# First full version of a DLRM tower: gathered embeddings, a two-layer CIN folded into third-moment matmuls, and a three-layer top MLP, in raw Bass with hand-placed semaphores and shared SBUF regions

A Trainium2 kernel in raw Bass, reviewed for correctness before it was run.

## The reference

~~~python
import numpy as np
import jax
import jax.numpy as jnp
def _softmax(x, axis=-1):
    return jax.nn.softmax(x, axis=axis)
def _gelu(x):
    return jax.nn.gelu(x, approximate=True)
def _silu(x):
    return jax.nn.silu(x)
def _sigmoid(x):
    return jax.nn.sigmoid(x)
def _layernorm(x, axis=-1, eps=1e-05):
    m = jnp.mean(x, axis=axis, keepdims=True)
    v = jnp.var(x, axis=axis, keepdims=True)
    return (x - m) / jnp.sqrt(v + eps)
def _scatter_add(tgt, idx, src, axis=0):
    return tgt.at[idx].add(src)
def _segment_sum(src, seg, n):
    return jax.ops.segment_sum(src, seg, n)
kernel_name = 'mk_dlrm_tower_d1_rec_r8_67a9bd'
def setup_inputs(seed: int=0):
    np.random.seed(seed)
    _w = jnp.asarray
    def _rec_inputs():
        import jax
        import jax.numpy as jnp
        _tk = jax.random.key(seed)
        dense_ctx = jax.random.normal(jax.random.fold_in(_tk, 190), (512, 16), jnp.float32)
        ids = jnp.stack([jax.random.randint(jax.random.fold_in(_tk, 200 + f), (512,), 0, v, jnp.int32) for f, v in enumerate([1250, 1000, 12500, 12500, 125000, 1000, 125000, 12500, 125000, 1000, 1250, 12500, 12500, 1000, 1000, 125000, 125000, 1250, 125000, 1000, 12500, 1250, 12500, 12500, 1250, 1000])], axis=1)
        tbl_0 = 0.05 * jax.random.normal(jax.random.fold_in(_tk, 500 + 0), (1250, 32), jnp.float32)
        tbl_1 = 0.05 * jax.random.normal(jax.random.fold_in(_tk, 500 + 1), (1000, 32), jnp.float32)
        tbl_2 = 0.05 * jax.random.normal(jax.random.fold_in(_tk, 500 + 2), (12500, 32), jnp.float32)
        tbl_3 = 0.05 * jax.random.normal(jax.random.fold_in(_tk, 500 + 3), (12500, 32), jnp.float32)
        tbl_4 = 0.05 * jax.random.normal(jax.random.fold_in(_tk, 500 + 4), (125000, 32), jnp.float32)
        tbl_5 = 0.05 * jax.random.normal(jax.random.fold_in(_tk, 500 + 5), (1000, 32), jnp.float32)
        tbl_6 = 0.05 * jax.random.normal(jax.random.fold_in(_tk, 500 + 6), (125000, 32), jnp.float32)
        tbl_7 = 0.05 * jax.random.normal(jax.random.fold_in(_tk, 500 + 7), (12500, 32), jnp.float32)
        tbl_8 = 0.05 * jax.random.normal(jax.random.fold_in(_tk, 500 + 8), (125000, 32), jnp.float32)
        tbl_9 = 0.05 * jax.random.normal(jax.random.fold_in(_tk, 500 + 9), (1000, 32), jnp.float32)
        tbl_10 = 0.05 * jax.random.normal(jax.random.fold_in(_tk, 500 + 10), (1250, 32), jnp.float32)
        tbl_11 = 0.05 * jax.random.normal(jax.random.fold_in(_tk, 500 + 11), (12500, 32), jnp.float32)
        tbl_12 = 0.05 * jax.random.normal(jax.random.fold_in(_tk, 500 + 12), (12500, 32), jnp.float32)
        tbl_13 = 0.05 * jax.random.normal(jax.random.fold_in(_tk, 500 + 13), (1000, 32), jnp.float32)
        tbl_14 = 0.05 * jax.random.normal(jax.random.fold_in(_tk, 500 + 14), (1000, 32), jnp.float32)
        tbl_15 = 0.05 * jax.random.normal(jax.random.fold_in(_tk, 500 + 15), (125000, 32), jnp.float32)
        tbl_16 = 0.05 * jax.random.normal(jax.random.fold_in(_tk, 500 + 16), (125000, 32), jnp.float32)
        tbl_17 = 0.05 * jax.random.normal(jax.random.fold_in(_tk, 500 + 17), (1250, 32), jnp.float32)
        tbl_18 = 0.05 * jax.random.normal(jax.random.fold_in(_tk, 500 + 18), (125000, 32), jnp.float32)
        tbl_19 = 0.05 * jax.random.normal(jax.random.fold_in(_tk, 500 + 19), (1000, 32), jnp.float32)
        tbl_20 = 0.05 * jax.random.normal(jax.random.fold_in(_tk, 500 + 20), (12500, 32), jnp.float32)
        tbl_21 = 0.05 * jax.random.normal(jax.random.fold_in(_tk, 500 + 21), (1250, 32), jnp.float32)
        tbl_22 = 0.05 * jax.random.normal(jax.random.fold_in(_tk, 500 + 22), (12500, 32), jnp.float32)
        tbl_23 = 0.05 * jax.random.normal(jax.random.fold_in(_tk, 500 + 23), (12500, 32), jnp.float32)
        tbl_24 = 0.05 * jax.random.normal(jax.random.fold_in(_tk, 500 + 24), (1250, 32), jnp.float32)
        tbl_25 = 0.05 * jax.random.normal(jax.random.fold_in(_tk, 500 + 25), (1000, 32), jnp.float32)
        _rk = jax.random.fold_in(_tk, 7)
        W_top1 = 0.0606339 * jax.random.normal(jax.random.fold_in(_tk, 801), (272, 512), jnp.float32)
        W_top2 = 0.0441942 * jax.random.normal(jax.random.fold_in(_tk, 802), (512, 256), jnp.float32)
        W_top3 = 0.0625 * jax.random.normal(jax.random.fold_in(_tk, 803), (256, 1), jnp.float32)
        b_top1 = jnp.zeros((512,), jnp.float32)
        b_top2 = jnp.zeros((256,), jnp.float32)
        return (dense_ctx, ids, tbl_0, tbl_1, tbl_2, tbl_3, tbl_4, tbl_5, tbl_6, tbl_7, tbl_8, tbl_9, tbl_10, tbl_11, tbl_12, tbl_13, tbl_14, tbl_15, tbl_16, tbl_17, tbl_18, tbl_19, tbl_20, tbl_21, tbl_22, tbl_23, tbl_24, tbl_25, W_top1, b_top1, W_top2, b_top2, W_top3)
    dense_ctx, ids, tbl_0, tbl_1, tbl_2, tbl_3, tbl_4, tbl_5, tbl_6, tbl_7, tbl_8, tbl_9, tbl_10, tbl_11, tbl_12, tbl_13, tbl_14, tbl_15, tbl_16, tbl_17, tbl_18, tbl_19, tbl_20, tbl_21, tbl_22, tbl_23, tbl_24, tbl_25, W_top1, b_top1, W_top2, b_top2, W_top3 = _rec_inputs()
    def _L0_rec_setup():
        import jax, jax.numpy as jnp
        import numpy as np
        M_FIELDS = 26
        H1 = 128
        H2 = 128
        BATCH = 256
        EMB_K = 32
        def _cin_layer(x_prev, x0, W, b):
            return jnp.einsum('bik,bjk,hij->bhk', x_prev, x0, W) + b[None, :, None]
        key = jax.random.key(seed)
        k0, k1, k2, k3, k4 = jax.random.split(key, 5)
        inputs = jax.random.normal(k0, (BATCH, M_FIELDS, EMB_K), dtype=jnp.float32)
        W1 = jax.random.normal(k1, (H1, M_FIELDS, M_FIELDS), dtype=jnp.float32) * 0.05
        b1 = jax.random.normal(k2, (H1,), dtype=jnp.float32) * 0.05
        W2 = jax.random.normal(k3, (H2, H1, M_FIELDS), dtype=jnp.float32) * 0.05
        b2 = jax.random.normal(k4, (H2,), dtype=jnp.float32) * 0.05
        return {'inputs': inputs, 'W1': W1, 'b1': b1, 'W2': W2, 'b2': b2}
    _L0_rec_all = _L0_rec_setup()
    _L0_rec_in = {k: v for k, v in _L0_rec_all.items() if k in ('W1', 'b1', 'W2', 'b2')}
    del _L0_rec_all
    return {'dense_ctx': dense_ctx, 'ids': ids, 'tbl_0': tbl_0, 'tbl_1': tbl_1, 'tbl_2': tbl_2, 'tbl_3': tbl_3, 'tbl_4': tbl_4, 'tbl_5': tbl_5, 'tbl_6': tbl_6, 'tbl_7': tbl_7, 'tbl_8': tbl_8, 'tbl_9': tbl_9, 'tbl_10': tbl_10, 'tbl_11': tbl_11, 'tbl_12': tbl_12, 'tbl_13': tbl_13, 'tbl_14': tbl_14, 'tbl_15': tbl_15, 'tbl_16': tbl_16, 'tbl_17': tbl_17, 'tbl_18': tbl_18, 'tbl_19': tbl_19, 'tbl_20': tbl_20, 'tbl_21': tbl_21, 'tbl_22': tbl_22, 'tbl_23': tbl_23, 'tbl_24': tbl_24, 'tbl_25': tbl_25, 'W_top1': W_top1, 'b_top1': b_top1, 'W_top2': W_top2, 'b_top2': b_top2, 'W_top3': W_top3, 'L0_rec_W1': _L0_rec_in['W1'], 'L0_rec_b1': _L0_rec_in['b1'], 'L0_rec_W2': _L0_rec_in['W2'], 'L0_rec_b2': _L0_rec_in['b2']}
def reference(dense_ctx, ids, tbl_0, tbl_1, tbl_2, tbl_3, tbl_4, tbl_5, tbl_6, tbl_7, tbl_8, tbl_9, tbl_10, tbl_11, tbl_12, tbl_13, tbl_14, tbl_15, tbl_16, tbl_17, tbl_18, tbl_19, tbl_20, tbl_21, tbl_22, tbl_23, tbl_24, tbl_25, W_top1, b_top1, W_top2, b_top2, W_top3, L0_rec_W1, L0_rec_b1, L0_rec_W2, L0_rec_b2):
    import jax
    import jax.numpy as jnp
    def _L0_rec_ref(inputs, W1, b1, W2, b2):
        import jax, jax.numpy as jnp
        import numpy as np
        M_FIELDS = 26
        H1 = 128
        H2 = 128
        BATCH = 256
        EMB_K = 32
        def _cin_layer(x_prev, x0, W, b):
            return jnp.einsum('bik,bjk,hij->bhk', x_prev, x0, W) + b[None, :, None]
        x1 = _cin_layer(inputs, inputs, W1, b1)
        x2 = _cin_layer(x1, inputs, W2, b2)
        res = jnp.concatenate([x1, x2], axis=1)
        return jnp.sum(res, axis=-1)
    e = jnp.stack([tbl_0[ids[:, 0]], tbl_1[ids[:, 1]], tbl_2[ids[:, 2]], tbl_3[ids[:, 3]], tbl_4[ids[:, 4]], tbl_5[ids[:, 5]], tbl_6[ids[:, 6]], tbl_7[ids[:, 7]], tbl_8[ids[:, 8]], tbl_9[ids[:, 9]], tbl_10[ids[:, 10]], tbl_11[ids[:, 11]], tbl_12[ids[:, 12]], tbl_13[ids[:, 13]], tbl_14[ids[:, 14]], tbl_15[ids[:, 15]], tbl_16[ids[:, 16]], tbl_17[ids[:, 17]], tbl_18[ids[:, 18]], tbl_19[ids[:, 19]], tbl_20[ids[:, 20]], tbl_21[ids[:, 21]], tbl_22[ids[:, 22]], tbl_23[ids[:, 23]], tbl_24[ids[:, 24]], tbl_25[ids[:, 25]]], axis=1)
    z = _L0_rec_ref(e, L0_rec_W1, L0_rec_b1, L0_rec_W2, L0_rec_b2)
    z = z.reshape(z.shape[0], -1)
    h = jnp.concatenate([z, dense_ctx], axis=1)
    h = jnp.maximum(h @ W_top1 + b_top1, 0.0)
    h = jnp.maximum(h @ W_top2 + b_top2, 0.0)
    y = h @ W_top3
    return y
_drawn_inputs = setup_inputs
def setup_inputs(seed=0):
    import zlib
    import numpy as np
    out = dict(_drawn_inputs(seed))
    spreads = {'b_top1': (0.0, 2.0), 'b_top2': (0.0, 0.8)}
    factors = {'tbl_0': 8.0,
     'tbl_1': 8.0,
     'tbl_2': 8.0,
     'tbl_3': 8.0,
     'tbl_4': 8.0,
     'tbl_5': 8.0,
     'tbl_6': 8.0,
     'tbl_7': 8.0,
     'tbl_8': 8.0,
     'tbl_9': 8.0,
     'tbl_10': 8.0,
     'tbl_11': 8.0,
     'tbl_12': 8.0,
     'tbl_13': 8.0,
     'tbl_14': 8.0,
     'tbl_15': 8.0,
     'tbl_16': 8.0,
     'tbl_17': 8.0,
     'tbl_18': 8.0,
     'tbl_19': 8.0,
     'tbl_20': 8.0,
     'tbl_21': 7.843,
     'tbl_22': 8.0,
     'tbl_23': 8.0,
     'tbl_24': 8.0,
     'tbl_25': 8.0,
     'L0_rec_W1': 7.989,
     'L0_rec_W2': 4.2,
     'dense_ctx': 5.94}
    for name, (base, spread) in spreads.items():
        noise = np.random.default_rng([zlib.crc32(name.encode()), seed]).standard_normal(out[name].shape)
        drawn = base * np.exp(spread * noise) if base else spread * noise
        out[name] = jnp.asarray(drawn.astype(out[name].dtype))
    for name, factor in factors.items():
        out[name] = (out[name] * factor).astype(out[name].dtype)
    return out
~~~

## The kernel

A first version; none has passed the check yet.

The kernel computes the whole tower in fp32 by turning the two CIN layers into pair moments. Embeddings are gathered, transposed in 32x32 blocks and multiplied into within-half field pairs. Block-diagonal matmuls then give every pair-times-field sum over the embedding axis. `W1` and `W2` are contracted once into `D`, whose cross-half terms are folded onto within-half pairs and transposed into `VA` and `VB`, so each batch tile needs only short matmul chains before the top MLP. Setup, four batch tiles and the MLP are pipelined over the five engines, and the large setup matrix shares the `late` region with buffers needed only afterwards.

~~~python
import concourse.bass as bass
from concourse import mybir
from contextlib import ExitStack
def dlrm_cin_tower(nc, x, out):
    fp32 = mybir.dt.float32
    i32 = mybir.dt.int32
    ALU = mybir.AluOpType
    ACT = mybir.ActivationFunctionType
    P = 128
    B, F = x["ids"].shape
    K = x["tbl_0"].shape[1]
    H = x["L0_rec_W1"].shape[0]
    DC = x["dense_ctx"].shape[1]
    O1 = x["W_top2"].shape[0]
    O2 = x["W_top3"].shape[0]
    T = B // P
    Q = P // K
    NG = P // Q
    HF = F // 2
    OFF = HF * (HF - 1) // 2
    NP = HF + OFF
    ONE = NP
    EF = NP + 1
    MA = EF + F
    PB = MA
    NS = MA + NP
    DB = NP + 1
    DX = DB + NP
    ND = DX + HF * HF
    GP = 4
    NB = NG // GP
    RING = 4
    JG = -(-F // 4)
    W_AT_ONCE = 4
    C1, C2 = O1 // P, O2 // P
    def off(y):
        return HF + y * (y - 1) // 2
    ctx = ExitStack()
    with ctx:
        def sb(name, shape, dt=fp32):
            return ctx.enter_context(nc.sbuf_tensor(name, shape, dt))
        def sem(name):
            return ctx.enter_context(nc.semaphore(name))
        idx = sb("idx", [P, T, F], i32)
        E = sb("E", [P, T, F, K])
        late = sb("late", [P, NS * NG + 2 * JG * P + 2 * (2 + C1 + C2) * P])
        taken = [0]
        def part(n):
            taken[0] += n * P
            return late[:, taken[0] - n * P:taken[0]].rearrange("p (n b) -> p n b", b=P)
        D = late[:, 0:F * ND].rearrange("p (j n) -> p j n", n=ND)
        PT1 = late[:, 0:NS * NG].rearrange("p (s g) -> p s g", g=NG)
        taken[0] = NS * NG
        PT = [sb("PT0", [P, NS, NG]), PT1]
        BD = [sb(f"BD{i}", [P, NG, Q * F]) for i in range(2)]
        CA = [sb(f"CA{i}", [P, F, P]) for i in range(2)]
        CB = [sb(f"CB{i}", [P, F, P]) for i in range(2)]
        G4 = [part(JG) for i in range(2)]
        w1 = sb("w1", [H, F, F])
        w2 = CA[1][:, :, :].rearrange("p a b -> p (a b)").rearrange("p (m j) -> p m j", j=F)
        w2T = CB[1]
        S = sb("S", [H, ND])
        VA = sb("VA", [NP + 1, F, H])
        VB = sb("VB", [NP, F, H])
        W1G = sb("W1G", [4 * F, JG, H])
        ident = sb("ident", [P, P])
        wt1 = sb("wt1", [P, 2, O1])
        wt1d = sb("wt1d", [DC, O1])
        wt2 = sb("wt2", [P, C1, O2])
        wt3 = sb("wt3", [P, C2])
        bt1 = sb("bt1", [P, C1])
        bt2 = sb("bt2", [P, C2])
        b12 = sb("b12", [P, 2])
        b12k = sb("b12k", [P, 2])
        dn = sb("dn", [P, T, DC])
        dT = sb("dT", [DC, T, P])
        z = [part(2) for i in range(2)]
        h1 = [part(C1) for i in range(2)]
        h2 = [part(C2) for i in range(2)]
        y = sb("y", [1, T, P])
        bank = [ctx.enter_context(nc.psum_tensor(f"bank{i}", [P, 512], fp32)) for i in range(8)]
        ids_in, w1_in, w2_in, b12_in, b1_in = sem("ids_in"), sem("w1_in"), sem("w2_in"), sem("b12_in"), sem("b1_in")
        top_in, dn_in = sem("top_in"), sem("dn_in")
        gathered = [sem(f"gathered{t}") for t in range(T)]
        ident_zero, ident_ok = sem("ident_zero"), sem("ident_ok")
        s_ready = sem("s_ready")
        bd_zero = sem("bd_zero")
        prep_ps = sem("prep_ps")
        prep_sb = sem("prep_sb")
        sym_ok = sem("sym_ok")
        chain = sem("chain")
        e_ok = sem("e_ok")
        bd_ok = sem("bd_ok")
        pair_ok = sem("pair_ok")
        c_ps = sem("c_ps")
        c_sb = sem("c_sb")
        g_in = [sem(f"g_in{i}") for i in range(2)]
        f_done = sem("f_done")
        z_ok = sem("z_ok")
        l1_ps, l1_ok = sem("l1_ps"), sem("l1_ok")
        l2_ps, l2_ok = sem("l2_ps"), sem("l2_ok")
        l3_ps, y_ok, y_out = sem("l3_ps"), sem("y_ok"), sem("y_out")
        prep = ([("w2T", j) for j in range(0, F, W_AT_ONCE)] + [("d", 0)] + [("D", j) for j in range(F)]
                + [("w1", s) for s in range(0, JG, W_AT_ONCE)])
        prep_late = [("VA", j) for j in range(0, F, W_AT_ONCE)] + [("VB", j) for j in range(0, F, W_AT_ONCE)]
        N_W2T = -(-F // W_AT_ONCE)
        UNITS = 2 * NB
        def prep_bank(n):
            return bank[4 + n % RING]
        def g_rows(s):
            return min(4, F - 4 * s)
        block = ctx.enter_context(nc.Block())
        @block.sync
        def _(sp):
            sp.dma_start(idx[:, :, :], x["ids"].rearrange("(t p) f -> p t f", p=P)).then_inc(ids_in, 16)
            sp.dma_start(w2[:, :, :], x["L0_rec_W2"][:, :, :]).then_inc(w2_in, 16)
            sp.dma_start(w1[:, :, :], x["L0_rec_W1"][:, :, :]).then_inc(w1_in, 16)
            b1c = x["L0_rec_b1"].rearrange("(h o) -> h o", o=1)
            b2c = x["L0_rec_b2"].rearrange("(h o) -> h o", o=1)
            sp.dma_start(S[:, NP:NP + 1], b1c).then_inc(b1_in, 16)
            sp.dma_start(b12[:, 0:1], b1c).then_inc(b12_in, 16)
            sp.dma_start(b12[:, 1:2], b2c).then_inc(b12_in, 16)
            sp.dma_start(dn[:, :, :], x["dense_ctx"].rearrange("(t p) c -> p t c", p=P)).then_inc(dn_in, 16)
            sp.dma_start(wt1[:, :, :], x["W_top1"][0:2 * P, :].rearrange("(c p) o -> p c o", p=P)).then_inc(top_in, 16)
            sp.dma_start(wt1d[:, :], x["W_top1"][2 * P:, :]).then_inc(top_in, 16)
            sp.dma_start(wt2[:, :, :], x["W_top2"].rearrange("(p c) o -> p c o", c=C1)).then_inc(top_in, 16)
            sp.dma_start(wt3[:, :], x["W_top3"].rearrange("(p c) o -> p (c o)", c=C2)).then_inc(top_in, 16)
            sp.dma_start(bt1[:, :], x["b_top1"].rearrange("(p c) -> p c", c=C1)).then_inc(top_in, 16)
            sp.dma_start(bt2[:, :], x["b_top2"].rearrange("(p c) -> p c", c=C2)).then_inc(top_in, 16)
            for t in range(T):
                sp.wait_ge(c_sb, UNITS * (t + 1))
                if t >= 2:
                    sp.wait_ge(f_done, t - 1)
                for q in range(4):
                    n = len(range(q, F, 4))
                    sp.dma_start(G4[t % 2][q * F:(q + 1) * F, 0:n, :],
                                 CA[t % 2][EF:EF + F, q::4, :]).then_inc(g_in[t % 2], 16)
            sp.wait_ge(y_ok, T)
            sp.dma_start(out.rearrange("b o -> o b"), y[:, :, :].rearrange("o t p -> o (t p)")).then_inc(y_out, 16)
            sp.wait_ge(y_out, 16)
        @block.gpsimd
        def _(pool):
            nc.gpsimd.memset(ident[:, :], 0.0).then_inc(ident_zero, 1)
            pool.wait_ge(ident_zero, 1)
            nc.gpsimd.affine_select(out=ident[:, :], in_=ident[:, :], compare_op=ALU.not_equal, fill=1.0, base=0,
                                    pattern=[[-1, P]], channel_multiplier=1).then_inc(ident_ok, 1)
            pool.wait_ge(ids_in, 16)
            for t in range(T):
                for f in range(F):
                    pool.indirect_dma_start(
                        out=E[:, t, f, :], out_offset=None, in_=x[f"tbl_{f}"][:, :],
                        in_offset=bass.IndirectOffsetOnAxis(ap=idx[:, t, f:f + 1], axis=0)).then_inc(gathered[t], 16)
        @block.vector
        def _(dve):
            links = [0]
            def link(ins):
                links[0] += 1
                ins.then_inc(chain, 1)
                dve.wait_ge(chain, links[0])
            for i in range(2):
                last = nc.vector.memset(BD[i][:, :, :], 0.0)
            last.then_inc(bd_zero, 1)
            dve.wait_ge(w1_in, 16)
            wf = w1[:, :, :].rearrange("p i j -> p (i j)")
            for half, base in ((0, 0), (HF, DB)):
                d0 = half * (F + 1)
                nc.vector.tensor_copy(S[:, base:base + HF], wf[:, d0:d0 + (HF - 1) * (F + 1) + 1:F + 1])
                for n in range(1, HF):
                    nc.vector.tensor_tensor(S[:, base + off(n):base + off(n) + n], w1[:, half:half + n, half + n],
                                            w1[:, half + n, half:half + n], ALU.add)
            nc.vector.tensor_tensor(S[:, DX:].rearrange("p (a b) -> p a b", b=HF), w1[:, 0:HF, HF:],
                                    w1[:, HF:, 0:HF].rearrange("p b a -> p a b"), ALU.add).then_inc(s_ready, 1)
            dve.wait_ge(b12_in, 32)
            nc.vector.tensor_scalar(b12k[:, :], b12[:, :], float(K), None, ALU.mult)
            def pairs(t):
                buf = PT[t % 2]
                dve.wait_ge(gathered[t], 16 * F)
                if t == 1:
                    dve.wait_ge(prep_ps, len(prep) + len(prep_late))
                if t >= 2:
                    dve.wait_ge(c_ps, UNITS * (t - 1))
                if t < 2:
                    nc.vector.memset(buf[:, ONE, :], 1.0)
                nc.vector.transpose(buf[:, EF:EF + F, :].rearrange("p f g -> p (f g)"),
                                    E[:, t, :, :].rearrange("p f k -> p (f k)")).then_inc(e_ok, 1)
                dve.wait_ge(e_ok, t + 1)
                for half, base in ((EF, 0), (EF + HF, PB)):
                    e = buf[:, half:half + HF, :]
                    last = nc.vector.tensor_tensor(buf[:, base:base + HF, :], e, e, ALU.mult)
                    for n in range(1, HF):
                        last = nc.vector.tensor_tensor(buf[:, base + off(n):base + off(n) + n, :], e[:, 0:n, :],
                                                       e[:, n:n + 1, :].to_broadcast([P, n, NG]), ALU.mult)
                last.then_inc(pair_ok, 1)
            def symmetrize():
                dve.wait_ge(prep_sb, len(prep))
                X = D[:, :, DX:].rearrange("p j (a b) -> p j a b", b=HF)
                Df = D[:, :, :].rearrange("p j n -> p (j n)")
                for n in range(HF):
                    link(nc.vector.tensor_tensor(D[:, HF:, n], D[:, HF:, n], X[:, n, n, :], ALU.add))
                    link(nc.vector.tensor_tensor(D[:, 0:HF, DB + n], D[:, 0:HF, DB + n], X[:, HF + n, :, n], ALU.add))
                for n in range(1, HF):
                    a = D[:, HF:, off(n):off(n) + n]
                    b = D[:, 0:HF, DB + off(n):DB + off(n) + n]
                    link(nc.vector.tensor_tensor(a, a, X[:, 0:n, n, :].rearrange("p x b -> p b x"), ALU.add))
                    link(nc.vector.tensor_tensor(b, b, X[:, HF:HF + n, :, n].rearrange("p x a -> p a x"), ALU.add))
                    link(nc.vector.tensor_tensor(a, a, X[:, n, 0:n, :].rearrange("p x b -> p b x"), ALU.add))
                    link(nc.vector.tensor_tensor(b, b, X[:, HF + n, :, 0:n], ALU.add))
                nc.vector.tensor_copy(y[:, 0, 0:1], D[0:1, 0, 0:1]).then_inc(sym_ok, 1)
            def z_out(t):
                dve.wait_ge(f_done, t + 1)
                if t >= 2:
                    dve.wait_ge(l1_ps, t - 1)
                zb = bank[4 + t % 2]
                nc.vector.tensor_scalar(z[t % 2][:, 0, :], zb[:, P:2 * P], b12k[:, 0:1], None, ALU.add)
                nc.vector.tensor_scalar(z[t % 2][:, 1, :], zb[:, 0:P], b12k[:, 1:2], None, ALU.add).then_inc(z_ok, 1)
            def relu(dst, src, bias, n):
                for c in range(n):
                    last = nc.vector.tensor_scalar(dst[:, c, :], src[:, c * P:(c + 1) * P], bias[:, c:c + 1], 0.0,
                                                   ALU.add, ALU.max)
                return last
            def l1_out(t):
                dve.wait_ge(l1_ps, t + 1)
                if t >= 2:
                    dve.wait_ge(l2_ps, t - 1)
                relu(h1[t % 2], bank[6], bt1, C1).then_inc(l1_ok, 1)
            def l2_out(t):
                dve.wait_ge(l2_ps, t + 1)
                if t >= 2:
                    dve.wait_ge(l3_ps, t - 1)
                relu(h2[t % 2], bank[7], bt2, C2).then_inc(l2_ok, 1)
            def l3_out(t):
                dve.wait_ge(l3_ps, t + 1)
                nc.vector.tensor_copy(y[:, t, :], bank[7][0:1, 2 * P:3 * P]).then_inc(y_ok, 1)
            dve.wait_ge(top_in, 16 * 6)
            pairs(0)
            symmetrize()
            pairs(1)
            for t in range(2, T):
                z_out(t - 2)
                pairs(t)
                l1_out(t - 2)
                l2_out(t - 2)
                l3_out(t - 2)
            for t in range(T - 2, T):
                z_out(t)
                l1_out(t)
                l2_out(t)
                l3_out(t)
        @block.scalar
        def _(act):
            def empty(plan, first):
                for n, (kind, j) in enumerate(plan, first):
                    act.wait_ge(prep_ps, n + 1)
                    src = prep_bank(n)
                    if kind == "d":
                        dst, src = dT[:, :, :], src[0:DC, 0:T * P].rearrange("c (t p) -> c t p", p=P)
                    elif kind == "D":
                        dst, src = D[:, j, :], src[:, 0:ND]
                    else:
                        full = {"w2T": w2T, "w1": W1G, "VA": VA, "VB": VB}[kind]
                        m = min(W_AT_ONCE, full.shape[1] - j)
                        dst = full[:, j:j + m, :]
                        src = src[0:full.shape[0], 0:m * P].rearrange("p (j h) -> p j h", h=H)
                    nc.scalar.copy(dst, src).then_inc(prep_sb, 1)
            def block_diagonal(t):
                act.wait_ge(e_ok, t + 1)
                if t == 0:
                    act.wait_ge(bd_zero, 1)
                if t >= 2:
                    act.wait_ge(c_ps, UNITS * (t - 1))
                for q in range(Q):
                    rows = slice(q * K, (q + 1) * K)
                    last = nc.scalar.copy(BD[t % 2][rows, :, q * F:(q + 1) * F],
                                          PT[t % 2][rows, EF:EF + F, :].rearrange("p f g -> p g f"))
                last.then_inc(bd_ok, 1)
            def moments(t):
                if t >= 2:
                    act.wait_ge(f_done, t - 1)
                    act.wait_ge(g_in[t % 2], 64 * (t // 2))
                for n in range(UNITS):
                    u = UNITS * t + n
                    act.wait_ge(c_ps, u + 1)
                    C, rows = ((CA, MA), (CB, NP))[n % 2]
                    g0 = (n // 2) * GP
                    dst = C[t % 2][0:rows, :, :].rearrange("s j (q g) -> s g q j", q=Q)[:, g0:g0 + GP, :, :]
                    src = bank[u % RING][0:rows, 0:GP * Q * F].rearrange("s (g q j) -> s g q j", g=GP, q=Q)
                    for g in range(GP):
                        last = nc.scalar.copy(dst[:, g, :, :], src[:, g, :, :])
                    last.then_inc(c_sb, 1)
            empty(prep, 0)
            for t in range(T):
                block_diagonal(t)
                moments(t)
                if t == 0:
                    empty(prep_late, len(prep))
        @block.tensor
        def _(pe):
            def fill(plan, first):
                for n, (kind, j) in enumerate(plan, first):
                    if n >= RING:
                        pe.wait_ge(prep_sb, n - RING + 1)
                    ps = prep_bank(n)
                    if kind == "w2T":
                        for i in range(j, min(j + W_AT_ONCE, F)):
                            last = nc.tensor.transpose(ps[:, (i - j) * P:(i - j + 1) * P], w2[:, :, i], ident[:, :])
                    elif kind == "d":
                        pe.wait_ge(dn_in, 16)
                        for t in range(T):
                            last = nc.tensor.transpose(ps[0:DC, t * P:(t + 1) * P], dn[:, t, :], ident[:, :])
                    elif kind == "D":
                        if j == 0:
                            pe.wait_ge(prep_sb, N_W2T)
                            pe.wait_ge(s_ready, 1)
                            pe.wait_ge(b1_in, 16)
                        last = nc.tensor.matmul(ps[:, 0:ND], w2T[:, j, :], S[:, :], start=True, stop=True)
                    elif kind == "w1":
                        for s in range(j, min(j + W_AT_ONCE, JG)):
                            k = g_rows(s) * F
                            src = w1[:, :, :].rearrange("h i j -> h (i j)")[:, 4 * s * F:4 * s * F + k]
                            last = nc.tensor.transpose(ps[0:k, (s - j) * P:(s - j + 1) * P], src, ident[:, :])
                    else:
                        lo, m = {"VA": (0, NP + 1), "VB": (DB, NP)}[kind]
                        for i in range(j, min(j + W_AT_ONCE, F)):
                            last = nc.tensor.transpose(ps[0:m, (i - j) * P:(i - j + 1) * P], D[:, i, lo:lo + m],
                                                       ident[:, :])
                    last.then_inc(prep_ps, 1)
            def moments(t):
                pe.wait_ge(pair_ok, t + 1)
                pe.wait_ge(bd_ok, t + 1)
                for n in range(UNITS):
                    u = UNITS * t + n
                    if u >= RING:
                        pe.wait_ge(c_sb, u - RING + 1)
                    lo, m = ((0, MA), (PB, NP))[n % 2]
                    for i in range(GP):
                        g = (n // 2) * GP + i
                        last = nc.tensor.matmul(bank[u % RING][0:m, i * Q * F:(i + 1) * Q * F],
                                                PT[t % 2][:, lo:lo + m, g], BD[t % 2][:, g, :], start=True, stop=True)
                    last.then_inc(c_ps, 1)
            def final(t):
                pe.wait_ge(c_sb, UNITS * (t + 1))
                if t == 0:
                    pe.wait_ge(prep_sb, len(prep) + len(prep_late))
                if t >= 2:
                    pe.wait_ge(z_ok, t - 1)
                zb = bank[4 + t % 2]
                for j in range(F):
                    nc.tensor.matmul(zb[:, 0:P], VA[:, j, :], CA[t % 2][0:NP + 1, j, :], start=(j == 0), stop=False)
                    nc.tensor.matmul(zb[:, 0:P], VB[:, j, :], CB[t % 2][0:NP, j, :], start=False, stop=(j == F - 1))
                pe.wait_ge(g_in[t % 2], 64 * (t // 2 + 1))
                for s in range(JG):
                    k = g_rows(s) * F
                    last = nc.tensor.matmul(zb[:, P:2 * P], W1G[0:k, s, :], G4[t % 2][0:k, s, :],
                                            start=(s == 0), stop=(s == JG - 1))
                last.then_inc(f_done, 1)
            def layer1(t):
                pe.wait_ge(z_ok, t + 1)
                if t == 0:
                    pe.wait_ge(top_in, 16 * 6)
                if t >= 1:
                    pe.wait_ge(l1_ok, t)
                for c in range(C1):
                    dst = bank[6][:, c * P:(c + 1) * P]
                    for i in range(2):
                        nc.tensor.matmul(dst, wt1[:, i, c::C1], z[t % 2][:, i, :], start=(i == 0), stop=False)
                    last = nc.tensor.matmul(dst, wt1d[:, c::C1], dT[:, t, :], start=False, stop=True)
                last.then_inc(l1_ps, 1)
            def layer2(t):
                pe.wait_ge(l1_ok, t + 1)
                if t >= 1:
                    pe.wait_ge(l2_ok, t)
                for c in range(C2):
                    for i in range(C1):
                        last = nc.tensor.matmul(bank[7][:, c * P:(c + 1) * P], wt2[:, i, c::C2], h1[t % 2][:, i, :],
                                                start=(i == 0), stop=(i == C1 - 1))
                last.then_inc(l2_ps, 1)
            def layer3(t):
                pe.wait_ge(l2_ok, t + 1)
                if t >= 1:
                    pe.wait_ge(y_ok, t)
                for i in range(C2):
                    last = nc.tensor.matmul(bank[7][0:1, 2 * P:3 * P], wt3[:, i:i + 1], h2[t % 2][:, i, :],
                                            start=(i == 0), stop=(i == C2 - 1))
                last.then_inc(l3_ps, 1)
            pe.wait_ge(ident_ok, 1)
            pe.wait_ge(w2_in, 16)
            pe.wait_ge(w1_in, 16)
            fill(prep, 0)
            moments(0)
            pe.wait_ge(sym_ok, 1)
            fill(prep_late, len(prep))
            for t in range(1, T):
                final(t - 1)
                if t >= 2:
                    layer1(t - 2)
                moments(t)
                if t >= 2:
                    layer2(t - 2)
                    layer3(t - 2)
            layer1(T - 2)
            final(T - 1)
            layer2(T - 2)
            layer3(T - 2)
            layer1(T - 1)
            layer2(T - 1)
            layer3(T - 1)
def kernel(**inputs):
    import numpy as _np
    import concourse.bacc as _bacc
    from concourse import mybir as _mybir
    from concourse.bass_utils import run_bass_kernel_spmd as _run
    nc = _bacc.Bacc("TRN2", target_bir_lowering=False, num_devices=1)
    arrays, args = {}, {}
    for name in inputs:
        a = _np.ascontiguousarray(inputs[name])
        arrays[f"in_{name}_dram"] = a
        args[name] = nc.dram_tensor(f"in_{name}_dram", a.shape, _mybir.dt.from_np(a.dtype), kind="ExternalInput").ap()
    rows = inputs["ids"].shape[0]
    out = nc.dram_tensor("out_0_dram", (rows, 1), _mybir.dt.float32, kind="ExternalOutput").ap()
    dlrm_cin_tower(nc, args, out)
    r = _run(nc, [arrays], core_ids=[0])
    return r.results[0]["out_0_dram"]
~~~

## The check

The check is the build for the chip, then a run in the instruction-level simulator with its race detector on. The run must end, and the outputs must be finite and agree with the reference within bounds. The ways it can end:

A. it passes
B. a data race: two accesses to the same memory (SBUF, PSUM or DRAM) that nothing orders, a PSUM bank conflict among them
C. a semaphore race: a wait that different increments can meet, or an increment or clear that is not ordered with a wait and can change what the wait sees
D. deadlock or hang: instructions wait on each other for ever, whether the build finds the cycle, the simulator stops, or the run times out
E. NaN or inf turns up in an output or on the way
F. wrong values: finite, but they differ from the reference by more than the check allows
G. a read of memory that was never written or still holds another tile's data, or an access out of bounds
H. the build refuses the kernel: no space, an operand or instruction that the hardware rules do not allow, or a check of the builder such as low-precision accumulation
I. the chip stops the program with an error

## The review, before the run

Sizes: T=4, Q=4, NG=32, HF=13, NP=91, EF=92, MA=118, NS=209, ND=352, JG=7, UNITS=16. `prep` has 36 entries and `prep_late` has 14.

**Least trusted: the aliases inside `late`.** `D = late[:, 0:F * ND]` covers columns 0..9151. `PT1` covers 0..6687, `G4[0]` 6688..7583, `G4[1]` 7584..8479, `z` 8480..8991, and `h1[0]` starts at 8992. Each tenant must wait until `D` is dead, which happens when the `prep_late` transposes finish (`prep_ps` = 50).
- `PT1`: `pairs(1)` waits `prep_ps, len(prep) + len(prep_late)`. Safe.
- `G4[1]`: SP at t=1 waits `c_sb` 32. Those units follow PE's `moments(1)`, which comes after `fill(prep_late, ...)`. Safe.
- `z` and `h1[0]`: both are written after `f_done` 1, and `final(0)` waits `prep_sb` 50. Safe.
- `G4[0]`: SP at t=0 has only `sp.wait_ge(c_sb, UNITS * (t + 1))`, that is 16. PE runs `fill(prep)`, `moments(0)`, `wait_ge(sym_ok, 1)`, then `fill(prep_late)`. ACT runs `moments(0)` before `empty(prep_late)`. So `c_sb` = 16 depends on `pair_ok` and `bd_ok`, and on neither `sym_ok` nor the late transposes.

`G4[0]` begins at 6688 = 19·352, so its DMAs write `D[0:104, 19..21, ...]`. DVE's `symmetrize()` reads and writes those columns, and PE reads them in the VA and VB groups for i=16..23. Nothing orders either engine with the DMA.

The window is real. When ACT signals `c_sb` 16 it has emptied no late bank, so PE can be at most four groups into the fourteen. The groups j=16 and j=20 of VA, and all of VB, are still to come.

**Counts.** `gathered[t]` gets 26·16 and the wait is `16 * F`. `top_in` gets 96 and `b12_in` gets 32, each waited in full. `g_in[i]` gets 64 per use. The second use is issued only after `f_done` shows that the first wait was met. `chain` is one engine's own counter. No semaphore race found.

**Deadlock.** `pairs(t)` precedes `l1_out(t-2)` on DVE, and `moments(t)` precedes `layer2(t-2)` on PE. `symmetrize` needs only `prep_sb` 36, which ACT reaches with PE after `s_ready`, and DVE raises `s_ready` before `symmetrize`. The tail order also closes. No cycle found.

**PSUM.** Moments use banks 0..3 behind `c_sb, u - RING + 1`. Prep uses banks 4..7 behind `prep_sb, n - RING + 1`. `final(0)` waits for all 50 evacuations before reusing bank 4. `layer2(t)` waits `l1_ok` t+1, which DVE issues after `l3_out(t-1)`, so bank 7 does not collide. Accumulation groups in one bank run one after another, so clearing the written-bits loses no partial sum.

**Other reuse.** `w2` in `CA[1]` and `w2T` in `CB[1]` are overwritten only by `moments(1)`, ordered through `c_ps`. PT, BD, CA and CB at t≥2 are guarded by `c_ps`, `f_done` and `g_in`. The DVE read after write on the transpose waits `e_ok`.

**Uninitialised reads.** The last `w1` group copies PSUM rows 52..103 of a short transpose. Bank 7 was filled at n=3 and n=31, so they hold finite stale data, and `final` reads only `0:k` rows.

**Values.** S covers 0..351 with b1 in column 91. The cross-term folds, the `W1G` against `G4` row order, the `c::C1` layouts and `K`·bias all agree with the reference.

**Build.** SBUF is about 211.9 kB per partition. The Trainium skill's SBUF page leaves about 208 KiB (212,992 bytes) usable, so it is tight but seems to fit. Partition starts are legal for the engines.

Chances: A 4%, B 82%, C 2%, D 1%, E 1%, F 3%, G 1%, H 6%, I 0%.

Forecast: B

## The result

The version failed with a data race.

~~~text
RaceCondition: Single-core race (core 0)
WRITE(late) without proper synchronization with prior op READ(late) which is DVE instruction #72, but this WRITE is only synchronized with DVE instructions through #58. The current op is SDMA packets on HWDGE queue of SP (qSPDynamicHW) engines 0,1,2,3,4,5,6,7,8,9,10,11,12 (#13 on engine 0).
Prior Instruction I-502 : DVE TensorTensor wait:S[chain]>=13 out=[dt.float32@late_set+98:[[10528, 128], [352, 13]]] in=[dt.float32@late_set+98:[[10528, 128], [352, 13]], dt.float32@late_set+6877:[[10528, 128], [13, 13]]] op=AluOpType.add  update:S[chain]++1
Current Instruction I-66 :  SP DMACopy wait:S[c_sb]>=16 out=[dt.float32@late_set+6688:[[10528, 26], [128, 7], [1, 128]]] in=[dt.float32@CA0_set+306176:[[3328, 26], [512, 7], [1, 128]]] queue=qSPDynamicHW mode=Copy oob_is_err=True cce_op=AluOpType.bypass single_packet=False ant_dge_precooked=False  update:S[g_in0]+=16
~~~

## The repair

A later version passed the same check. Against the failing version:

~~~diff
--- before.py
+++ after.py
@@ -129,6 +129,8 @@
             sp.dma_start(bt2[:, :], x["b_top2"].rearrange("(p c) -> p c", c=C2)).then_inc(top_in, 16)
             for t in range(T):
                 sp.wait_ge(c_sb, UNITS * (t + 1))
+                if t == 0:
+                    sp.wait_ge(prep_ps, len(prep) + len(prep_late))
                 if t >= 2:
                     sp.wait_ge(f_done, t - 1)
                 for q in range(4):
~~~

## Why

The fault is an alias whose new tenant starts without waiting for the old one. `D = late[:, 0:F * ND]` occupies columns 0 to 9151 of `late`. The region is then handed out again by `part(n)` from column 6688, so `G4[0]` covers columns 6688 to 7583. With `ND` = 352, column 6688 is the first column of row 19 of `D`, and `G4[0]` overlaps rows 19, 20 and the start of 21.

At t = 0 the SP queue has one guard in front of the copies into `G4[0]`: `sp.wait_ge(c_sb, UNITS * (t + 1))`, which is 16. ACT raises `c_sb` in `moments(0)` after PE's `c_ps`. PE's `moments(0)` waits for `pair_ok` and `bd_ok`, and on DVE that chain goes back only to the end of `pairs(0)`. DVE runs `symmetrize()` after that, and PE runs `fill(prep_late, len(prep))` later still. Both still use `D`.

The tool's numbers agree. Up to the end of `pairs(0)` DVE issues 2 memsets, 27 instructions that build `S`, one for `b12k`, and 28 in `pairs(0)`: a memset, a transpose and 26 products. That is 58, the instruction through which the DMA is said to be synchronised.

Number 72 is then the 14th instruction of `symmetrize()`, the second `link` of the trip n = 6, which fits its `wait:S[chain]>=13`. Its output starts at `DB + 6` = 98. Its second input, `X[:, HF + n, :, n]`, starts at 19·352 + 183 + 6 = 6877, inside `G4[0]`. The current operation is the q = 0 copy: 26 partitions at column 6688, read from row `EF` = 92 of `CA[0]` (92·3328 = 306176).

The repair adds, for t = 0, `sp.wait_ge(prep_ps, len(prep) + len(prep_late))`, that is 50. The 50th increment sits on the last transpose that reads `D`. PE starts those transposes only after `pe.wait_ge(sym_ok, 1)`, and DVE gives `sym_ok` after the last chained update. One wait therefore orders the DMA behind both DVE's and PE's uses. ACT's writes into `D` come earlier still, through `dve.wait_ge(prep_sb, len(prep))`.

This cures the race; it does not hide it. It makes no cycle either: the late transposes need ACT's evacuations, which follow `moments(0)` and do not depend on `g_in`. The trip t = 1 needs no extra wait, because `c_sb` = 32 depends on `pair_ok` = 2, and `pairs(1)` already waits for the same `prep_ps` count. The diff shows no other line.

The evidence leaves some things open. Earlier instructions also touch the overlap: the first `link` of n = 0 updates column 6688 through `D[:, HF:, n]`. Why the tool names number 72 among the conflicting accesses is not shown. The run stopped at this report, so a PE conflict in `VA` or `VB` is read from the code only.

## On a chip

It would be a real hazard on a chip: the Trainium skill's "Trainium Architecture — The Big Picture" says the engines are independent and that unsynchronised access to the same memory is a real hazard. By the code, an early DMA would put `G4[0]` data into rows of `D` that still feed `VA` and `VB`, and later `symmetrize()` writes could spoil `G4[0]`. That would give wrong outputs; whether the timing on a chip lets it happen is not shown.

## The review in hindsight

The review forecast B and named the place. The deciding step was to go through every tenant of `late` that overlaps `D` and ask which wait proves `D` dead. `PT1`, `G4[1]`, `z` and `h1[0]` each had one, and for `G4[0]` it found that `c_sb` = 16 depends "on `pair_ok` and `bd_ok`, and on neither `sym_ok` nor the late transposes". The tool confirms this with a DVE `symmetrize()` read of row 19, the first row the review listed.

It also showed that the window is open, by counting how far PE can be when ACT signals `c_sb` 16. It named both DVE and PE as users; the run's one report names DVE. The places it marked safe are consistent with the later version, which passed with that one wait added.

## What to carry to other kernels

When setup storage is reused by later buffers, list every tenant and, for its first write, find the wait that proves the old contents have had their last reader and last writer on every engine. A wait that proves the new data are ready, such as `c_sb` here, does not by itself show that the destination is free. Check the first trip by itself: in this kernel the second trip was covered by a chain that the first trip did not have. Where a single wait on the last reader's completion count is meant to cover several engines, check that this reader itself waits for the completion of the other users.
